# A change to a kernel

A Trainium2 kernel in raw Bass. Each change is traced through the code before it is run; then its result is given, and at the end why.

## The inputs

From the reference program:

~~~python
kernel_name = 'mk_recurrent_d1_jaxref_r4_177763'
_drawn_inputs = setup_inputs
def setup_inputs(seed: int=0):
    np.random.seed(seed)
    _w = jnp.asarray
    def _L0_attn_setup():
        import jax, jax.numpy as jnp
        import numpy as np
        D_INNER = 512
        D_STATE = 16
        DT_RANK = 128
        BATCH = 2
        SEQLEN = 512
        key = jax.random.key(seed)
        ks = jax.random.split(key, 5)
        x = jax.random.normal(ks[0], (BATCH, SEQLEN, D_INNER), dtype=jnp.float32)
        x_proj_w = jax.random.normal(ks[1], (DT_RANK + 2 * D_STATE, D_INNER), dtype=jnp.float32) * (1.0 / np.sqrt(D_INNER))
        dt_proj_w = jax.random.normal(ks[2], (D_INNER, DT_RANK), dtype=jnp.float32) * (1.0 / np.sqrt(DT_RANK))
        dt_proj_b = jax.random.normal(ks[3], (D_INNER,), dtype=jnp.float32) * 0.1
        a_init = jnp.broadcast_to(jnp.arange(1, D_STATE + 1, dtype=jnp.float32)[None, :], (D_INNER, D_STATE))
        A_log = jnp.log(a_init)
        D_param = jnp.ones((D_INNER,), dtype=jnp.float32)
        return {'x': x, 'x_proj_w': x_proj_w, 'dt_proj_w': dt_proj_w, 'dt_proj_b': dt_proj_b, 'A_log': A_log, 'D_param': D_param}
    _L0_attn_in = _L0_attn_setup()
    def _L0_ffn_setup():
        import jax, jax.numpy as jnp
        import numpy as np
        N, S, D = (8, 512, 512)
        O = 512
        E = 8
        K = 2
        key = jax.random.key(seed)
        ks = jax.random.split(key, 5)
        scale_in = 1.0 / np.sqrt(D)
        x = jax.random.normal(ks[0], (N, S, D), dtype=jnp.float32)
        gate_w = jax.random.uniform(ks[1], (D, E), dtype=jnp.float32, minval=-scale_in, maxval=scale_in)
        gate_b = jax.random.uniform(ks[2], (E,), dtype=jnp.float32, minval=-scale_in, maxval=scale_in)
        expert_w = jax.random.uniform(ks[3], (E, D, O), dtype=jnp.float32, minval=-scale_in, maxval=scale_in)
        expert_b = jax.random.uniform(ks[4], (E, O), dtype=jnp.float32, minval=-scale_in, maxval=scale_in)
        return {'x': x, 'gate_w': gate_w, 'gate_b': gate_b, 'expert_w': expert_w, 'expert_b': expert_b}
    _L0_ffn_in = _L0_ffn_setup()
    _d = {'L0_attn_x': _L0_attn_in['x'], 'L0_attn_x_proj_w': _L0_attn_in['x_proj_w'], 'L0_attn_dt_proj_w': _L0_attn_in['dt_proj_w'], 'L0_attn_dt_proj_b': _L0_attn_in['dt_proj_b'], 'L0_attn_A_log': _L0_attn_in['A_log'], 'L0_attn_D_param': _L0_attn_in['D_param'], 'L0_ffn_gate_w': _L0_ffn_in['gate_w'], 'L0_ffn_gate_b': _L0_ffn_in['gate_b'], 'L0_ffn_expert_w': _L0_ffn_in['expert_w'], 'L0_ffn_expert_b': _L0_ffn_in['expert_b']}
    _x0 = _d['L0_attn_x']
    _d['L0_attn_x'] = jax.random.normal(jax.random.fold_in(jax.random.key(seed), 1), (16, 512, 512), dtype=_x0.dtype)
    del _x0
    return _d
def setup_inputs(seed=0):
    import zlib
    import numpy as np
    out = dict(_drawn_inputs(seed))
    spreads = {'L0_attn_D_param': (1.0, 0.2)}
    factors = {}
    for name, (base, spread) in spreads.items():
        noise = np.random.default_rng([zlib.crc32(name.encode()), seed]).standard_normal(out[name].shape)
        drawn = base * np.exp(spread * noise) if base else spread * noise
        out[name] = jnp.asarray(drawn.astype(out[name].dtype))
    for name, factor in factors.items():
        out[name] = (out[name] * factor).astype(out[name].dtype)
    return out
~~~

## The kernel

This version passes the check below. Parts that the changes do not touch are left out, as marked.

~~~python
from contextlib import ExitStack
import concourse.bass as bass
from concourse import mybir
ALU = mybir.AluOpType
ACT = mybir.ActivationFunctionType
AXIS = mybir.AxisListType
F32 = mybir.dt.float32
F32R = mybir.dt.float32r
U32 = mybir.dt.uint32
P = 128
LN_EPS = 1e-5
DA_BANKS = 3
D_SLOTS = 4
QUAD = 4
STEPS = {2: "Z1", 9: "Z2", 16: "NT0", 18: "NT1", 20: "NT2", 22: "NT3", 24: "NX0", 26: "NX1", 28: "Z3",
         35: "NK", 40: "NR", 41: "NS", 46: "NZ0"}
LEAD_STEPS = ["NT0", "NT1", "NT2", "NT3", "NX0", "NX1", "NR", "NS", "NZ0", "NK"]
ORDER = list(STEPS.values())
COPY_LAG = 6
DELTA_LAG = 10
DVE_LAG = 6
STATS_AT = 2
ROOT_AT = 8
NEWTON_AT = 8
APPLY_AT = 11
GATE_AT = 32
RANK_AT = 38
XD_AT = 11
XD_ADD_AT = 1
POOL_C = (1, 2, 1, 1, 1, 1, 1, 1, 2, 1, 1, 1, 1, 1, 2, 2)
TILES = 15
TILE_AT = {8 + (i * 36) // 10: i for i in range(TILES)}
TURN_LEAD = 4
EVAC_LAG = 1
RELU_LAG = 7
SIG_AT = (29, 31, 45, 47)
OUT_AT = (28, 31, 44, 47)
FIRST_AT = {3: (0, 1), 4: (2, 3)}
SECOND_AT = {5: (0, 1), 6: (2, 3)}
SCATTER_AT = {10: (0, 1), 11: (2, 3, 4), 12: (5, 6, 7)}
STORE_LAG = RELU_LAG + 1
ROWS_AT = (57, 60)
FIRST_ROWS_AT = (5, 6)
def build(nc, x, xw, dw, db, alog, dpar, gw, gb, ew, eb, out):
    B, T, D = x.shape
    R = dw.shape[0]
    N = alog.shape[2]
    E = gw.shape[1]
    DT, TT = D // P, T // P
    UNITS = DT * N
    NQ = N // QUAD
    QUADS = DT * NQ
    PROJ = R + 2 * N + E
    BLK = 2 * TT
    WRING = 3
    CONST = 5 + TILES + E
    CONST_P = CONST + E + 4
    ND = [QUAD - c for c in POOL_C]
    DVE_C = sum(ND)
    ctx = ExitStack()
    with ctx:
        def sb(name, shape, dt=F32):
            return ctx.enter_context(nc.sbuf_tensor(name, shape, dt))
        def psum(name, shape):
            return ctx.enter_context(nc.psum_tensor(name, shape, F32))
        def sem(name):
            return ctx.enter_context(nc.semaphore(name))
        bc_dram = nc.dram_tensor("bc_rows", (B, 2 * N * T), F32, kind="Internal").ap()
        xs_dram = [nc.dram_tensor(f"xs_rows{i}", (TILES * P, D), F32, kind="Internal").ap() for i in range(2)]
        ys_dram = [nc.dram_tensor(f"ys_rows{i}", (TILES * P, D), F32, kind="Internal").ap() for i in range(2)]
        scan_ps = psum("scan_ps", [P, DA_BANKS, T])
        y_ps = psum("y_ps", [P, 2, TT, P])
        xt_ps = psum("xt_ps", [P, DT, P])
        z_ps = psum("z_ps", [P, D])
        proj_ps = psum("proj_ps", [P, T])
        ident = sb("ident", [P, P])
# ... lines 77 to 88 left out
        gb_sb = sb("gb_sb", [P, E])
        eb_sb = sb("eb_sb", [P, D], F32R)
        w_sb = sb("w_sb", [P, WRING, DT, D])
        xn = sb("xn", [P, TT, D])
        stats = sb("stats", [P, TT, 6])
# ... lines 94 to 126 left out
        expert_u = sb("expert_u", [P, 2, TILES], U32)
        expert_hot = sb("expert_hot", [P, 2, TILES], F32R)
        row_f = sb("row_f", [P, BLK])
        row_u = sb("row_u", [P, 2, BLK], U32)
        xs = sb("xs", [P, 2, D])
        xsT = sb("xsT", [P, 2, DT, P])
        r_sb = sb("r_sb", [P, 2, D])
        acc = sb("acc", [P, TT, D])
# ... lines 135 to 137 left out
        x_in = sem("x_in")
        w_in = [sem(f"w_in{r}") for r in range(WRING)]
        b_in = [sem(f"b_in{q}") for q in range(NQ)]
        c_in = [sem(f"c_in{q}") for q in range(NQ)]
        xo_in = [sem("xo_in0"), sem("xo_in1")]
        xs_in = [sem("xs_in0"), sem("xs_in1")]
# ... lines 144 to 185 left out
        xst_ready = sem("xst_ready")
        z_done = sem("z_done")
        r_ready = sem("r_ready")
        sig_step = sem("sig_step")
        sig_ready = sem("sig_ready")
        out_step = sem("out_step")
        out_sum = sem("out_sum")
        def from_start(count):
            return max(count, 0) if isinstance(count, int) else count
        def is_last(b):
            return isinstance(b, int) and b == B - 1
        def is_first(b):
            return isinstance(b, int) and b == 0
        def step_no(b, name):
            if b is None:
                return LEAD_STEPS.index(name)
            order = [s for s in ORDER if s[0] != "N"] if is_last(b) else ORDER
            return b * len(ORDER) + (len(LEAD_STEPS) + order.index(name))
        def next_step(b, name):
            return step_no(None, name) if is_first(b) else step_no(b - 1, name)
        def delta_step(b, dt):
            return next_step(b, "NZ0") if dt == 0 else step_no(b, f"Z{dt}")
        def back(j, ring):
            return ring if j >= ring else j + UNITS - max(i for i in range(UNITS) if i % ring == j)
        def on_dve(j):
            return j % QUAD < ND[j // QUAD]
        def dve_no(b, j):
            return b * DVE_C + (sum(ND[:j // QUAD]) + j % QUAD)
        def quad_no(b, q):
            return b * QUADS + q
        def tile_no(b, i):
            return b * TILES + i
        def in_ring(pair, par, i):
            return pair * TILES + (par * TILES + i) // 2
        block = ctx.enter_context(nc.Block())
        def over_batches(eng, body):
            body(0, 0, 0)
            body(1, 1, 0)
            with eng.Fori(1, B // 2 - 1) as i:
                body(i * 2, 0, i)
                body(i * 2 + 1, 1, i)
            body(B - 2, 0, B // 2 - 1)
            body(B - 1, 1, B // 2 - 1)
        @block.sync
        def _(sp):
            def load_x(b):
                if b > 0:
                    sp.wait_ge(proj_done, next_step(b - 1, "NT3") + 1)
                    sp.wait_ge(sorted_st, b * BLK * 16)
                sp.dma_start(xn[:], x[b].rearrange("(t p) d -> p t d", p=P)).then_inc(x_in, 16)
            def zero_rows(i):
                for t in range(0, TILES, TT):
                    n = min(TT, TILES - t)
                    sp.dma_start(xs_dram[i][t * P:(t + n) * P, :].rearrange("(t p) d -> p t d", p=P),
                                 acc[:, 0:n, :]).then_inc(zero_st, 16)
            def send_bc(b):
                sp.wait_ge(proj_used, next_step(b, "NS") + 1)
                sp.dma_start(bc_dram[bass.ds(b, 1), :].rearrange("a (r t) -> (a r) t", t=T),
                             bc_row[:]).then_inc(bc_out, 16)
            def load_bc(b, q, which):
                dst, s, base = (b_sb, b_in, 0) if which == "b" else (c_sb, c_in, N * T)
                src = bc_dram[bass.ds(b, 1), base + q * QUAD * T:base + (q + 1) * QUAD * T]
                src = src.rearrange("a f -> (a f)").partition_broadcast(P)
                sp.dma_start(dst[:, q * QUAD:(q + 1) * QUAD, :].rearrange("p n t -> p (n t)"),
                             src).then_inc(s[q], 16)
            def next_b(b, q):
                sp.wait_ge(dbx_ready, quad_no(b, QUADS - NQ + q) + 1)
                load_bc(b + 1, q, "b")
            def next_c(b, q):
                sp.wait_ge(pp_ready, quad_no(b, QUADS - NQ + q) + 1)
                load_bc(b + 1, q, "c")
            def load_w(b, i):
                g = tile_no(b, i)
                sp.wait_ge(tiles_ready, b + 1)
                sp.wait_ge(z_done, from_start(g - WRING + 1))
                e = sp.value_load(expert_u[0:1, b % 2, i:i + 1], min_val=0, max_val=E - 1)
                sp.dma_start(w_sb[:, i % WRING], ew[bass.ds(e, 1)].rearrange("a (c k) o -> k (a c) o", k=P)
                             ).then_inc(w_in[i % WRING], 16)
            def load_xo(b, tt):
                sp.wait_ge(out_sum, from_start(b * TT + tt - 1))
                sp.dma_start(xo[:, tt % 2], x[b, tt * P:(tt + 1) * P, :]).then_inc(xo_in[tt % 2], 16)
            def store_out(b, tt):
                sp.wait_ge(out_sum, b * TT + tt + 1)
                sp.dma_start(out[b, tt * P:(tt + 1) * P, :], acc[:, tt]).then_inc(out_st[tt], 16)
            load_x(0)
            for dst, src in ((xwg_sb[:, :, 0:R + 2 * N], xw.rearrange("(c k) r -> k c r", k=P)), (dw_sb[:], dw),
                             (db_sb[:], db), (a_sb[:], alog), (dpar_sb[:], dpar),
                             (xwg_sb[:, :, R + 2 * N:], gw.rearrange("(c k) e -> k c e", k=P)),
                             (gb_sb[:], gb.rearrange("a e -> (a e)").partition_broadcast(P)),
                             (s_sb[0:E, 0, 0, :], eb), (s_sb[32:32 + E, 0, 0, :], eb)):
                sp.dma_start(dst, src).then_inc(w_const, 16)
            sp.wait_ge(acc_zero, 1)
            zero_rows(0)
            send_bc(0)
            sp.wait_ge(bc_out, 16)
            for q in range(NQ):
                load_bc(0, q, "b")
                load_bc(0, q, "c")
            zero_rows(1)
            load_w(0, 0)
            load_w(0, 1)
            load_x(1)
            for b in range(B):
                nxt = b < B - 1
                for i in range(TILES):
                    if i + 2 < TILES:
                        load_w(b, i + 2)
                    elif nxt:
                        load_w(b + 1, i + 2 - TILES)
                    if b > 0:
                        if i < NQ - 1:
                            next_c(b - 1, i + 1)
                        if i == 4:
                            load_xo(b - 1, 0)
                            load_xo(b - 1, 1)
                        if i == 9:
                            store_out(b - 1, 0)
                            load_xo(b - 1, 2)
                            store_out(b - 1, 1)
                            load_xo(b - 1, 3)
                        if i == 12:
                            store_out(b - 1, 2)
                    if nxt:
                        if i == 11:
                            send_bc(b + 1)
                        if i == 12:
                            sp.wait_ge(bc_out, (b + 2) * 16)
                            next_b(b, 0)
                        if i == 13:
                            next_b(b, 1)
                            if b > 0:
                                store_out(b - 1, 3)
                            if b < B - 2:
                                load_x(b + 2)
                        if i == 14:
                            next_b(b, 2)
                            next_b(b, 3)
                            next_c(b, 0)
            store_out(B - 2, 3)
            for tt in range(TT):
                load_xo(B - 1, tt)
                if tt >= 1:
                    store_out(B - 1, tt - 1)
            store_out(B - 1, TT - 1)
            for tt in range(TT):
                sp.wait_ge(out_st[tt], B * 16)
        @block.gpsimd
        def _(pool):
            nc.gpsimd.memset(ident[:], 0.0).then_inc(const_p, 1)
            nc.gpsimd.memset(pick_f[:], 0.0).then_inc(const_p, 1)
            nc.gpsimd.memset(tri[:], 1.0).then_inc(const_p, 1)
            nc.gpsimd.memset(ones[:], 1.0).then_inc(const_p, 1)
            nc.gpsimd.memset(seg[:], 1.0).then_inc(const_p, 1)
            for i in range(TILES):
                nc.gpsimd.memset(iota[:, i:i + 1], float(i)).then_inc(const_p, 1)
            for e in range(E):
                nc.gpsimd.memset(thr[:, e:e + 1], float(e * P)).then_inc(const_p, 1)
            pool.wait_ge(const_p, CONST)
            for e in range(E):
                nc.gpsimd.memset(seg[:, e * BLK:e * BLK + 1], 0.0).then_inc(const_p, 1)
            nc.gpsimd.affine_select(out=ident[:], in_=ident[:], compare_op=ALU.not_equal, fill=1.0,
                                    base=0, pattern=[[-1, P]], channel_multiplier=1).then_inc(const_p, 1)
            nc.gpsimd.affine_select(out=tri[:], in_=tri[:], compare_op=ALU.is_gt, fill=0.0,
                                    base=0, pattern=[[1, P]], channel_multiplier=-1).then_inc(const_p, 1)
            nc.gpsimd.affine_select(out=pick_f[:], in_=pick_f[:], compare_op=ALU.not_equal, fill=1.0,
                                    base=0, pattern=[[-1, E]], channel_multiplier=1).then_inc(const_p, 1)
            pool.wait_ge(const_p, CONST + E + 3)
            nc.gpsimd.affine_select(out=pick_f[:], in_=pick_f[:], compare_op=ALU.not_equal, fill=1.0,
                                    base=-32, pattern=[[-1, E]], channel_multiplier=1).then_inc(const_p, 1)
            def dbx_quad(b, j):
                dt, q = j // NQ, j % NQ
                if q == 0:
                    pool.wait_ge(u_ready, b * DT + dt + 1)
                if dt == 0:
                    pool.wait_ge(b_in[q], (b + 1) * 16)
                pool.wait_ge(scanned, from_start((quad_no(b, j) - 1) * QUAD))
                nc.gpsimd.tensor_tensor(dbx[:, j % 2], b_sb[:, q * QUAD:(q + 1) * QUAD, :],
                                        u_sb[:, dt % 2, :].unsqueeze(1).to_broadcast([P, QUAD, T]),
                                        ALU.mult).then_inc(dbx_ready, 1)
            def times_c_quad(b, q):
                no = quad_no(b, q)
                if q < NQ:
                    pool.wait_ge(c_in[q], (b + 1) * 16)
                pool.wait_ge(scanned, (no + 1) * QUAD)
                pool.wait_ge(p_ready, dve_no(b, q * QUAD + ND[q] - 1) + 1)
                pool.wait_ge(pp_used, from_start(no - 1))
                n = (q % NQ) * QUAD + ND[q]
                nc.gpsimd.tensor_tensor(pp_sb[:, q % 2, 0:POOL_C[q]], h_sb[:, q % 2, 0:POOL_C[q]],
                                        c_sb[:, n:n + POOL_C[q], :], ALU.mult).then_inc(pp_ready, 1)
            def scatter(b, par, blks):
                if 0 in blks:
                    pool.wait_ge(rows_ready, b + 1)
                    pool.wait_ge(xn_ready, (b + 1) * TT)
                    pool.wait_ge(xt_done, from_start((b - 1) * TILES))
                    pool.wait_ge(zero_st, 2 * 4 * 16)
                    nc.gpsimd.tensor_tensor(pool_pad[:, 0:1], ones[:, 0:1], ones[:, 0:1], ALU.mult)
                for blk in blks:
                    nc.gpsimd.indirect_dma_start(
                        xs_dram[par], bass.IndirectOffsetOnAxis(ap=row_u[:, par, blk:blk + 1], axis=0),
                        xn[:, blk % TT, :], None).then_inc(sorted_st, 16)
            def gather_first(b, par, pair, tts):
                if 0 in tts:
                    pool.wait_ge(ys_out[0], in_ring(pair, par, TILES + 1) * 16)
                    pool.wait_ge(ys_out[1], in_ring(pair, par, TILES) * 16)
                for tt in tts:
                    pool.wait_ge(out_st[tt], b * 16)
                nc.gpsimd.tensor_tensor(pool_pad[:, 1 + tts[0] // 2:2 + tts[0] // 2], ones[:, 0:1], ones[:, 0:1], ALU.mult)
                for tt in tts:
                    nc.gpsimd.indirect_dma_start(
                        acc[:, tt, :], None, ys_dram[par],
                        bass.IndirectOffsetOnAxis(ap=row_u[:, par, tt:tt + 1], axis=0)).then_inc(acc_in[tt], 16)
            def gather_second(b, par, tts):
                for tt in tts:
                    pool.wait_ge(acc_in[tt], b * 32 + 16)
                nc.gpsimd.tensor_tensor(pool_pad[:, 3 + tts[0] // 2:4 + tts[0] // 2], ones[:, 0:1], ones[:, 0:1], ALU.mult)
                for tt in tts:
                    nc.gpsimd.indirect_dma_start(
                        acc[:, tt, :], None, ys_dram[par],
                        bass.IndirectOffsetOnAxis(ap=row_u[:, par, TT + tt:TT + tt + 1], axis=0),
                        compute_op=ALU.add).then_inc(acc_in[tt], 16)
            def batch(b, par, pair):
                before = pair if par else pair - 1
                for j in range(QUADS):
                    dbx_quad(b, j)
                    if is_first(b) and j == 1:
                        scatter(0, 0, range(BLK))
# ... lines 412 to 428 left out
        def _(act):
            def ln_root(b):
                act.wait_ge(bn_done, b * 8 + 3)
                nc.scalar.activation(rstd[:], vpe[:], ACT.Ln).then_inc(ln_act, 1)
                act.wait_ge(ln_act, b * 2 + 1)
                nc.scalar.activation(rstd[:], rstd[:], ACT.Exp, scale=-0.5).then_inc(ln_act, 1)
            def ln_apply(b, tt):
                act.wait_ge(bn_done, (b + 1) * 8)
                nc.scalar.activation(xn[:, tt, :], xn[:, tt, :], ACT.Identity, scale=rstd[:, tt:tt + 1],
                                     bias=shift[:, tt:tt + 1]).then_inc(xn_ready, 1)
            def copy_t(b, par, dt, no):
                act.wait_ge(proj_done, no + 1)
                if dt == 0:
                    act.wait_ge(u_ready, from_start((b - 1) * DT))
                    act.wait_ge(xd_ready, from_start((b - 1) * DT))
                nc.scalar.activation(xT[:, par, dt, :], proj_ps[:], ACT.Copy).then_inc(proj_used, 1)
            def copy_tok(b, pair, no):
                act.wait_ge(proj_done, no + 1)
                act.wait_ge(hot_ready, b)
                nc.scalar.activation(tok[:, 2 * pair:2 * pair + 2, :],
                                     proj_ps[:, 0:2 * PROJ].rearrange("p (t r) -> p t r", r=PROJ),
                                     ACT.Copy).then_inc(proj_used, 1)
            def copy_dun(no):
                act.wait_ge(proj_done, no + 1)
                nc.scalar.activation(dun[:], proj_ps[:], ACT.Copy).then_inc(proj_used, 1)
            def copy_bc(b, no):
                act.wait_ge(proj_done, no + 1)
                act.wait_ge(bc_out, b * 16)
                nc.scalar.activation(bc_row[:], proj_ps[0:2 * N, :], ACT.Copy).then_inc(proj_used, 1)
            def softplus(b, dt, no):
                k = b * DT + dt
                act.wait_ge(proj_done, no + 1)
                act.wait_ge(dbx_ready, from_start((k - 1) * NQ))
                bias = db_sb[:, dt:dt + 1]
                exp_part = u_sb[:, dt % 2, :]
                nc.scalar.activation(exp_part, proj_ps[:], ACT.Abs, bias=bias).then_inc(sp_step, 1)
                nc.scalar.activation(proj_ps[:], proj_ps[:], ACT.Relu, bias=bias).then_inc(sp_max, 1)
                act.wait_ge(sp_step, k * 2 + 1)
                nc.scalar.activation(exp_part, exp_part, ACT.Exp, scale=-1.0).then_inc(sp_step, 1)
                act.wait_ge(sp_step, k * 2 + 2)
                nc.scalar.activation(exp_part, exp_part, ACT.Ln, bias=1.0).then_inc(sp_ready, 1)
            def keep_delta(b, dt):
                act.wait_ge(u_ready, b * DT + dt + 1)
                nc.scalar.activation(delta[:, dt % 2, :], proj_ps[:], ACT.Copy).then_inc(proj_used, 1)
            def times_d(b, par, dt):
                act.wait_ge(proj_used, next_step(b, f"NT{dt}") + 1)
                act.wait_ge(xd_used, b * DT + dt)
                nc.scalar.activation(xD[:], xT[:, par, dt, :], ACT.Copy,
                                     scale=dpar_sb[:, dt:dt + 1]).then_inc(xd_ready, 1)
# ... lines 478 to 490 left out
            def copy_y(b, par, dt):
                k = b * DT + dt
                act.wait_ge(p_used, dve_no(b, dt * N + N - QUAD + ND[dt * NQ + NQ - 1] - 1) + 1)
                act.wait_ge(pp_used, (k + 1) * NQ)
                act.wait_ge(out_sum, from_start((b - 1) * TT))
                nc.scalar.activation(s_sb[:, par, :, dt * P:(dt + 1) * P], y_ps[:, dt % 2],
                                     ACT.Copy).then_inc(y_used, 1)
            def keep_turned(b, par, i):
                g = tile_no(b, i)
                act.wait_ge(xt_done, g + 1)
                act.wait_ge(z_done, from_start(g - 1))
                nc.scalar.activation(xsT[:, (par * TILES + i) % 2], xt_ps[:], ACT.Copy).then_inc(xst_ready, 1)
            def tile_relu(b, par, pair, i):
                slot = (par * TILES + i) % 2
                act.wait_ge(z_done, tile_no(b, i) + 1)
                act.wait_ge(ys_out[slot], in_ring(pair, par, i) * 16)
                nc.scalar.activation(r_sb[:, slot], z_ps[:], ACT.Relu, scale=0.5).then_inc(r_ready, 1)
            def load_rows(b, par, i):
                slot = (par * TILES + i) % 2
                act.wait_ge(xt_done, from_start(tile_no(b, i) - 1))
                if i < 2:
                    act.wait_ge(sorted_st, (b + 1) * BLK * 16)
                nc.scalar.dma_start(xs[:, slot], xs_dram[par][i * P:(i + 1) * P, :]).then_inc(xs_in[slot], 16)
            def store_rows(b, par, i):
                slot = (par * TILES + i) % 2
                act.wait_ge(r_ready, tile_no(b, i) + 1)
                if i == 0:
                    for tt in range(TT):
                        act.wait_ge(acc_in[tt], from_start((b - 1) * 32))
                nc.scalar.dma_start(ys_dram[par][i * P:(i + 1) * P, :], r_sb[:, slot]).then_inc(ys_out[slot], 16)
            def sigmoid(b, tt, copied):
                act.wait_ge(y_used, copied)
                c = b * TT * 2 + tt * 2
                z = y_ps[:, tt // 2].rearrange("p t q -> p (t q)")
                act.wait_ge(acc_in[tt], (b + 1) * 32)
                act.wait_ge(out_sum, from_start(b * TT + tt))
                nc.scalar.activation(z, acc[:, tt], ACT.Exp, scale=-1.0).then_inc(sig_step, 1)
                act.wait_ge(sig_step, c + 1)
                nc.scalar.activation(z, z, ACT.Ln, bias=1.0).then_inc(sig_step, 1)
                act.wait_ge(sig_step, c + 2)
                nc.scalar.activation(z, z, ACT.Exp, scale=-1.0).then_inc(sig_ready, 1)
# ... lines 532 to 548 left out
            def batch(b, par, pair):
                nxt = not is_last(b)
                for j in range(UNITS):
# ... lines 552 to 578 left out
                    if j % N == XD_AT and j // N < DT - 1:
                        times_d(b, par, j // N + 1)
                    if j - EVAC_LAG in TILE_AT:
                        keep_turned(b, par, TILE_AT[j - EVAC_LAG])
                        if TILE_AT[j - EVAC_LAG] + 2 < TILES:
                            load_rows(b, par, TILE_AT[j - EVAC_LAG] + 2)
                    if j in FIRST_ROWS_AT and is_first(b):
                        load_rows(0, 0, FIRST_ROWS_AT.index(j))
                    if j in ROWS_AT and nxt:
                        load_rows(b + 1, 1 - par, ROWS_AT.index(j))
                    if j - RELU_LAG in TILE_AT:
                        tile_relu(b, par, pair, TILE_AT[j - RELU_LAG])
                    if j - RELU_LAG + UNITS in TILE_AT and not is_first(b):
                        tile_relu(b - 1, 1 - par, pair if par else pair - 1, TILE_AT[j - RELU_LAG + UNITS])
                    if j - STORE_LAG in TILE_AT:
                        store_rows(b, par, TILE_AT[j - STORE_LAG])
                    if j - STORE_LAG + UNITS in TILE_AT and not is_first(b):
                        store_rows(b - 1, 1 - par, TILE_AT[j - STORE_LAG + UNITS])
                    if j % N == 12:
                        if j >= N:
# ... lines 599 to 605 left out
            for j in range(STORE_LAG + 1):
                if j < RELU_LAG and j - RELU_LAG + UNITS in TILE_AT:
                    tile_relu(B - 1, 1, B // 2 - 1, TILE_AT[j - RELU_LAG + UNITS])
                if j < STORE_LAG and j - STORE_LAG + UNITS in TILE_AT:
                    store_rows(B - 1, 1, TILE_AT[j - STORE_LAG + UNITS])
            copy_y(B - 1, 1, DT - 1)
            for tt in range(TT):
                sigmoid(B - 1, tt, B * DT)
        @block.vector
        def _(dve):
            def ln_stats(b, tt):
                dve.wait_ge(x_in, (b + 1) * 16)
                nc.vector.bn_stats(stats[:, tt, :], xn[:, tt, :]).then_inc(bn_done if tt == TT - 1 else bn_part, 1)
            def ln_var(b):
                dve.wait_ge(bn_part, (b + 1) * (TT - 1))
                dve.wait_ge(bn_done, b * 8 + 1)
                nc.vector.memset(pad[:], 0.0)
                for tt in range(TT):
                    last = nc.vector.bn_aggr(mv[:, tt, :], stats[:, tt, :])
                last.then_inc(bn_done, 1)
                dve.wait_ge(bn_done, b * 8 + 2)
                nc.vector.tensor_scalar(vpe[:], mv[:, :, 1], LN_EPS, None, ALU.add).then_inc(bn_done, 1)
# ... lines 628 to 640 left out
            def delta_u(b, par, dt):
                k = b * DT + dt
                dve.wait_ge(sp_ready, k + 1)
                dve.wait_ge(sp_max, k + 1)
                nc.vector.tensor_tensor(proj_ps[:], proj_ps[:], u_sb[:, dt % 2, :], ALU.add).then_inc(d_sum, 1)
                dve.wait_ge(d_sum, k + 1)
                dve.wait_ge(proj_used, next_step(b, f"NT{dt}") + 1)
                nc.vector.tensor_tensor(u_sb[:, dt % 2, :], proj_ps[:], xT[:, par, dt, :],
                                        ALU.mult).then_inc(u_ready, 1)
            GATE_CHAIN = 5
            def gate(b):
                dve.wait_ge(proj_used, next_step(b, "NX1") + 1)
                c = b * GATE_CHAIN
                nc.vector.tensor_tensor(logit[:], tok[:, :, R + 2 * N:],
                                        gb_sb[:].unsqueeze(1).to_broadcast([P, TT, E]), ALU.add).then_inc(gate_step, 1)
                dve.wait_ge(gate_step, c + 1)
                nc.vector.memset(pad[:], 0.0)
# ... lines 658 to 667 left out
                dve.wait_ge(gate_step, c + 4)
                nc.vector.tensor_tensor(hot[:, :, 0:TT], iota[:, 0:E].unsqueeze(2).to_broadcast([P, E, TT]),
                                        topf[:, :, 0].unsqueeze(1).to_broadcast([P, E, TT]),
                                        ALU.is_equal).then_inc(gate_step, 1)
                nc.vector.tensor_tensor(hot[:, :, TT:BLK], iota[:, 0:E].unsqueeze(2).to_broadcast([P, E, TT]),
                                        topf[:, :, 1].unsqueeze(1).to_broadcast([P, E, TT]),
                                        ALU.is_equal).then_inc(hot_ready, 1)
            RANK_CHAIN = 9
            def rank(b, par):
# ... lines 677 to 683 left out
                dve.wait_ge(rank_step, c + 1)
                nc.vector.tensor_tensor(over[:], by_expert[:, :, BLK - 1].unsqueeze(2).to_broadcast([P, E, E]),
                                        thr[:].unsqueeze(1).to_broadcast([P, E, E]), ALU.is_gt).then_inc(rank_step, 1)
                dve.wait_ge(rank_step, c + 2)
                nc.vector.tensor_reduce(tiles_of[:], over[:], AXIS.X, ALU.add).then_inc(rank_step, 1)
# ... lines 689 to 692 left out
                nc.vector.tensor_tensor(tiles_from[:], tiles_to[:], tiles_of[:], ALU.subtract).then_inc(rank_step, 1)
                nc.vector.tensor_tensor(upto[:], tiles_to[:].unsqueeze(1).to_broadcast([P, TILES, E]),
                                        iota[:].unsqueeze(2).to_broadcast([P, TILES, E]), ALU.is_le
                                        ).then_inc(rank_step, 1)
                dve.wait_ge(rank_step, c + 5)
                nc.vector.scalar_tensor_tensor(place[:], tiles_from[:].unsqueeze(2).to_broadcast([P, E, BLK]),
                                               float(P), by_expert, ALU.mult, ALU.add).then_inc(rank_step, 1)
                dve.wait_ge(rank_step, c + 7)
# ... lines 701 to 709 left out
                nc.vector.tensor_copy(expert_u[:, par, :], expert_f[:]).then_inc(tiles_ready, 1)
                nc.vector.tensor_scalar(expert_hot[:, par, :], expert_f[:], pidx[:, 0:1], None,
                                        ALU.is_equal).then_inc(ehot_ready, 1)
                dve.wait_ge(place_hot, b + 1)
# ... lines 714 to 732 left out
            def times_c(b, j):
                dt, n = j // N, j % N
                u = b * UNITS + j
                dve.wait_ge(scanned, u + 1)
                if dt == 0 and n % QUAD == 0:
                    dve.wait_ge(c_in[n // QUAD], (b + 1) * 16)
                dve.wait_ge(p_used, from_start(dve_no(b, j) - D_SLOTS + 1))
                nc.vector.tensor_tensor(p_sb[:, dve_no(0, j) % D_SLOTS, :], scan_ps[:, j % DA_BANKS, :], c_sb[:, n, :],
                                        ALU.mult).then_inc(p_ready, 1)
            def combine(b, par, tt):
                c = b * TT * 2 + tt * 2
                z = y_ps[:, tt // 2].rearrange("p t q -> p (t q)")
                dve.wait_ge(sig_ready, b * TT + tt + 1)
                dve.wait_ge(acc_in[tt], (b + 1) * 32)
                nc.vector.tensor_tensor(z, z, acc[:, tt], ALU.mult).then_inc(out_step, 1)
                dve.wait_ge(y_used, (b + 1) * DT)
                dve.wait_ge(out_step, c + 1)
                nc.vector.tensor_tensor(z, z, s_sb[:, par, tt], ALU.mult).then_inc(out_step, 1)
                dve.wait_ge(out_step, c + 2)
                dve.wait_ge(xo_in[tt % 2], (b * 2 + tt // 2 + 1) * 16)
                nc.vector.tensor_tensor(acc[:, tt], z, xo[:, tt % 2], ALU.add).then_inc(out_sum, 1)
            nc.vector.memset(acc[:], 0.0).then_inc(acc_zero, 1)
            for tt in range(TT):
                ln_stats(0, tt)
            ln_var(0)
            ln_newton(0)
            dve.wait_ge(a_exp, 1)
            nc.vector.tensor_scalar(a_sb[:], a_sb[:], -1.0, None, ALU.mult).then_inc(a_ready, 1)
            dve.wait_ge(const_p, CONST_P)
            nc.vector.scalar_tensor_tensor(pick_f[:], iota[:, 0:E], 1.0, pick_f[:], ALU.add, ALU.mult).then_inc(eb_step, 1)
            nc.vector.memset(eb_sb[:].bitcast(F32), 0.0).then_inc(eb_step, 1)
            dve.wait_ge(eb_step, 2)
            dve.wait_ge(w_const, 9 * 16)
            nc.vector.tensor_reduce(pidx[:], pick_f[:], AXIS.X, ALU.add).then_inc(eb_step, 1)
            for lo in (0, 32):
                nc.vector.tensor_copy(eb_sb[lo:lo + E, :], s_sb[lo:lo + E, 0, 0, :]).then_inc(eb_step, 1)
            dve.wait_ge(eb_step, 5)
            nc.vector.tensor_scalar(pidx[:], pidx[:], -1.0, None, ALU.add).then_inc(eb_step, 1)
            nc.vector.tensor_tensor(eb_sb[32:32 + E, :], s_sb[32:32 + E, 0, 0, :], eb_sb[32:32 + E, :].bitcast(F32),
                                    ALU.subtract).then_inc(eb_step, 1)
            delta_u(0, 0, 0)
            gate(0)
            dve.wait_ge(eb_step, 7)
            rank(0, 0)
            def batch(b, par, pair):
                nxt = not is_last(b)
                for j in range(UNITS):
                    scan(b, j)
                    if nxt:
                        if j in (STATS_AT, STATS_AT + 1):
                            ln_stats(b + 1, 2 * (j - STATS_AT))
                            ln_stats(b + 1, 2 * (j - STATS_AT) + 1)
                        if j == STATS_AT + 2:
                            ln_var(b + 1)
                        if j == NEWTON_AT:
                            ln_newton(b + 1)
                        if j == GATE_AT:
                            gate(b + 1)
                        if j == RANK_AT:
                            rank(b + 1, 1 - par)
                    name = STEPS.get(j - DVE_LAG)
                    if name and name[0] == "Z":
                        delta_u(b, par, int(name[1]))
                    if name == "NZ0" and nxt:
                        delta_u(b + 1, 1 - par, 0)
                    if j in OUT_AT and not is_first(b):
                        combine(b - 1, 1 - par, OUT_AT.index(j))
                    if j >= 1 and on_dve(j - 1):
                        times_c(b, j - 1)
            over_batches(dve, batch)
            for tt in range(TT):
                combine(B - 1, 1, tt)
        @block.tensor
        def _(pe):
            def bank_free(no):
                pe.wait_ge(proj_used, no)
            def turn_x(b, dt, no):
                bank_free(no)
                if dt == 0:
                    pe.wait_ge(xn_ready, (b + 1) * TT)
                for tt in range(TT):
                    last = nc.tensor.matmul(proj_ps[:, tt * P:(tt + 1) * P], xn[:, tt, dt * P:(dt + 1) * P],
                                            ident[:], start=True, stop=True, is_transpose=True)
                last.then_inc(proj_done, 1)
            def x_proj_gate(par, half, no):
                bank_free(no)
                for tt in (2 * half, 2 * half + 1):
                    for c in range(DT):
                        last = nc.tensor.matmul(proj_ps[:, (tt % 2) * PROJ:(tt % 2 + 1) * PROJ],
                                                xT[:, par, c, tt * P:(tt + 1) * P], xwg_sb[:, c, :],
                                                start=(c == 0), stop=(c == DT - 1))
                last.then_inc(proj_done, 1)
            def turn_tok(lo, hi, no):
                bank_free(no)
                for tt in range(TT):
                    last = nc.tensor.matmul(proj_ps[0:hi - lo, tt * P:(tt + 1) * P], tok[:, tt, lo:hi],
                                            ident[:], start=True, stop=True, is_transpose=True)
                last.then_inc(proj_done, 1)
            def count_rows(b, no):
                bank_free(no)
                pe.wait_ge(hot_ready, b + 1)
                flat = hot[:].rearrange("p e k -> p (e k)")
                nc.tensor.matmul(proj_ps[:, 0:E * BLK], tri[:], flat, start=True, stop=True)
                nc.tensor.matmul(proj_ps[:, E * BLK:2 * E * BLK], ones[:, 0:1].to_broadcast([P, P]), flat,
                                 start=True, stop=True).then_inc(proj_done, 1)
            def dt_proj(dt, no):
                bank_free(no)
                nc.tensor.matmul(proj_ps[:], dw_sb[:, dt * P:(dt + 1) * P], dun[:],
                                 start=True, stop=True).then_inc(proj_done, 1)
            def turn_rows(b, par, pair, i):
                g = tile_no(b, i)
                slot = (par * TILES + i) % 2
                pe.wait_ge(xs_in[slot], (in_ring(pair, par, i) + 1) * 16)
                pe.wait_ge(xst_ready, g)
                for c in range(DT):
                    last = nc.tensor.matmul(xt_ps[:, c, :], xs[:, slot, c * P:(c + 1) * P], ident[:],
                                            start=True, stop=True, is_transpose=True)
                last.then_inc(xt_done, 1)
            def tile(b, par, i):
                g = tile_no(b, i)
                slot = (par * TILES + i) % 2
                pe.wait_ge(xst_ready, g + 1)
                pe.wait_ge(w_in[i % WRING], (b * (TILES // WRING) + i // WRING + 1) * 16)
                if i == 0:
                    pe.wait_ge(ehot_ready, b + 1)
                pe.wait_ge(r_ready, g)
                for c in range(DT):
                    nc.tensor.matmul(z_ps[:], xsT[:, slot, c, :], w_sb[:, i % WRING, c, :],
                                     start=(c == 0), stop=False)
                nc.tensor.matmul(z_ps[:], expert_hot[:, par, i:i + 1].to_broadcast([P, P]), eb_sb[:],
                                 start=False, stop=True).then_inc(z_done, 1)
            def add_y(b, j):
                dt, n = j // N, j % N
                k = b * DT + dt
                y = y_ps[:, dt % 2]
                if n == 0:
                    pe.wait_ge(y_used, from_start(k - 1))
                    if dt >= 2:
                        pe.wait_ge(out_sum, from_start(b * TT - TT + 2 * (dt - 1)))
                pe.wait_ge(p_ready, dve_no(b, j) + 1)
                slot = dve_no(0, j) % D_SLOTS
                for tt in range(TT):
                    last = nc.tensor.matmul(y[:, tt, :], p_sb[:, slot, tt * P:(tt + 1) * P], ident[:],
                                            start=(n == 0 and tt == 0), stop=False, is_transpose=True,
                                            skip_group_check=True)
                last.then_inc(p_used, 1)
                if n == XD_ADD_AT:
                    pe.wait_ge(xd_ready, k + 1)
                    for tt in range(TT):
                        last = nc.tensor.matmul(y[:, tt, :], xD[:, tt * P:(tt + 1) * P], ident[:],
                                                start=False, stop=False, is_transpose=True,
                                                skip_group_check=True)
                    last.then_inc(xd_used, 1)
            def add_y_quad(b, q):
                y = y_ps[:, (q // NQ) % 2]
                pe.wait_ge(pp_ready, quad_no(b, q) + 1)
                for i in range(POOL_C[q]):
                    for tt in range(TT):
                        last = nc.tensor.matmul(y[:, tt, :], pp_sb[:, q % 2, i, tt * P:(tt + 1) * P], ident[:],
                                                start=False, stop=(q % NQ == NQ - 1 and i == POOL_C[q] - 1),
                                                is_transpose=True, skip_group_check=True)
                last.then_inc(pp_used, 1)
            def steps_for(name, b, par, no):
                if name[:2] == "NT":
                    turn_x(b, int(name[2]), no)
                elif name[:2] == "NX":
                    x_proj_gate(par, int(name[2]), no)
                elif name == "NR":
                    turn_tok(0, R, no)
                elif name == "NS":
                    turn_tok(R, R + 2 * N, no)
                elif name == "NK":
                    count_rows(b, no)
                elif name == "NZ0":
                    dt_proj(0, no)
            pe.wait_ge(const_p, CONST_P)
            pe.wait_ge(eb_step, 7)
            for name in LEAD_STEPS:
                if name == "NX0":
                    pe.wait_ge(w_const, 9 * 16)
                steps_for(name, 0, 0, step_no(None, name))
            def batch(b, par, pair):
                for j in range(UNITS):
                    name = STEPS.get(j)
                    if name and name[0] == "N":
                        if not is_last(b):
                            steps_for(name, b + 1, 1 - par, step_no(b, name))
                    elif name:
                        dt_proj(int(name[1]), step_no(b, name))
                    if j + TURN_LEAD in TILE_AT:
                        turn_rows(b, par, pair, TILE_AT[j + TURN_LEAD])
                    if j in TILE_AT:
                        tile(b, par, TILE_AT[j])
                    if on_dve(j):
                        add_y(b, j)
                    if j % QUAD == 2:
                        q = j // QUAD - 2
                        if q >= 0:
                            add_y_quad(b, q)
                        elif not is_first(b):
                            add_y_quad(b - 1, q + QUADS)
            over_batches(pe, batch)
            for q in (QUADS - 2, QUADS - 1):
                add_y_quad(B - 1, q)
_SHAPES = {"out": (16, 512, 512)}
def kernel(L0_attn_x, L0_attn_x_proj_w, L0_attn_dt_proj_w, L0_attn_dt_proj_b, L0_attn_A_log, L0_attn_D_param,
           L0_ffn_gate_w, L0_ffn_gate_b, L0_ffn_expert_w, L0_ffn_expert_b):
    import numpy as np
    import concourse.bacc as bacc
    from concourse import mybir as mb
    from concourse.bass_utils import run_bass_kernel_spmd
    def lay(a):
        return np.ascontiguousarray(a)
    def by_tile(a):
        a = np.asarray(a)
        return lay(np.moveaxis(a.reshape(a.shape[0] // 128, 128, *a.shape[1:]), 0, 1))
    arrays = {
        "x": lay(L0_attn_x),
        "xw": lay(np.asarray(L0_attn_x_proj_w).T),
        "dw": lay(np.asarray(L0_attn_dt_proj_w).T),
        "db": by_tile(L0_attn_dt_proj_b),
        "alog": by_tile(L0_attn_A_log),
        "dpar": by_tile(L0_attn_D_param),
        "gw": lay(L0_ffn_gate_w),
        "gb": lay(np.asarray(L0_ffn_gate_b).reshape(1, -1)),
        "ew": lay(L0_ffn_expert_w),
        "eb": lay(L0_ffn_expert_b),
    }
    nc = bacc.Bacc("TRN2", target_bir_lowering=False, num_devices=1, dynamic_dma_scratch_size=4096)
    args = [nc.dram_tensor(f"in_{n}", a.shape, mb.dt.from_np(a.dtype), kind="ExternalInput").ap()
            for n, a in arrays.items()]
    out = nc.dram_tensor("out", _SHAPES["out"], mb.dt.float32, kind="ExternalOutput").ap()
    build(nc, *args, out)
    r = run_bass_kernel_spmd(nc, [{f"in_{n}": a for n, a in arrays.items()}], core_ids=[0])
    return r.results[0]["out"]
~~~

## The check

Each version is built for the chip and then run in the instruction-level simulator with its race detector on. The run must end, and the outputs must be finite and agree with the reference within bounds. A version can fail by a data race, a semaphore race, a deadlock, NaN or inf, wrong values, a read of memory that it has not written, or a refusal by the build. The simulator fills memory that was never written with NaN and refuses most reads of bytes that still belong to an earlier tile. The race detector takes semaphore waits and drains, with what follows from them, as order. Queue order serves between TensorE's matmuls and transposes, except in the row-tile case below; on another engine it does not order a compute instruction's write after an earlier compute instruction's read, whatever the distance. It also counts as data races, when nothing orders them, two engines on one PSUM bank and 32-partition quadrant, reads included; two matmuls from different row tiles of one tiling mode into one bank and quadrant; and two Pool instructions in which different Q7 cores both read or both write the same 16 partitions, the cores being counted from each operand's start partition. A wait on an engine's compute instruction covers its earlier compute instructions. Most reads of SBUF or PSUM bytes last written under another tensor's name are refused, padding included.

## Change 1, to the kernel above

~~~diff
--- before.py
+++ after.py
@@ -848,19 +848,24 @@
                     last = nc.tensor.matmul(xt_ps[:, c, :], xs[:, slot, c * P:(c + 1) * P], ident[:],
                                             start=True, stop=True, is_transpose=True)
                 last.then_inc(xt_done, 1)
-            def tile(b, par, i):
+            def tile(b, par, i, part):
                 g = tile_no(b, i)
                 slot = (par * TILES + i) % 2
+                if part == 1:
+                    for c in (DT - 2, DT - 1):
+                        nc.tensor.matmul(z_ps[:], xsT[:, slot, c, :], w_sb[:, i % WRING, c, :], start=False, stop=False,
+                                         skip_group_check=True)
+                    nc.tensor.matmul(z_ps[:], expert_hot[:, par, i:i + 1].to_broadcast([P, P]), eb_sb[:],
+                                     start=False, stop=True, skip_group_check=True).then_inc(z_done, 1)
+                    return
                 pe.wait_ge(xst_ready, g + 1)
                 pe.wait_ge(w_in[i % WRING], (b * (TILES // WRING) + i // WRING + 1) * 16)
                 if i == 0:
                     pe.wait_ge(ehot_ready, b + 1)
                 pe.wait_ge(r_ready, g)
-                for c in range(DT):
-                    nc.tensor.matmul(z_ps[:], xsT[:, slot, c, :], w_sb[:, i % WRING, c, :],
-                                     start=(c == 0), stop=False)
-                nc.tensor.matmul(z_ps[:], expert_hot[:, par, i:i + 1].to_broadcast([P, P]), eb_sb[:],
-                                 start=False, stop=True).then_inc(z_done, 1)
+                for c in (0, 1):
+                    nc.tensor.matmul(z_ps[:], xsT[:, slot, c, :], w_sb[:, i % WRING, c, :], start=(c == 0), stop=False,
+                                     skip_group_check=True)
             def add_y(b, j):
                 dt, n = j // N, j % N
                 k = b * DT + dt
@@ -922,7 +927,9 @@
                     if j + TURN_LEAD in TILE_AT:
                         turn_rows(b, par, pair, TILE_AT[j + TURN_LEAD])
                     if j in TILE_AT:
-                        tile(b, par, TILE_AT[j])
+                        tile(b, par, TILE_AT[j], 0)
+                    if j - 1 in TILE_AT:
+                        tile(b, par, TILE_AT[j - 1], 1)
                     if on_dve(j):
                         add_y(b, j)
                     if j % QUAD == 2:
~~~

### Trace

1. The diff, in order.
   - `tile` gains `part`. Part 1 issues chunks `c` = 2, 3 and the `expert_hot`/`eb_sb` matmul into `z_ps`, then `.then_inc(z_done, 1)`. It has no waits.
   - Part 0 keeps the waits on `xst_ready`, `w_in`, `ehot_ready` and `r_ready`, then issues chunks 0 and 1 with no increment.
   - All five matmuls gain `skip_group_check=True`.
   - In the TensorE `batch`, part 0 runs at `j in TILE_AT` and part 1 at `j - 1 in TILE_AT`, before that iteration's `add_y`.

2. Indices. `TILE_AT` has keys 8, 11, 15, 18, 22, 26, 29, 33, 36, 40, 44, 47, 51, 54, 58. Part 1 therefore runs at 9, 12, 16, 19, ..., 48, 52, 55, 59. Gaps are 3 or 4, so a part 1 always precedes the next part 0. The last, 59, is below `UNITS` = 4*16 = 64, so no tile is left half done, and `z_done` still rises 15 per batch.

3. Does anything clear or overwrite the open sum in `z_ps`? The PSUM tensors take 3 + 2 + 1 + 1 + 1 = 8 banks, and `z_ps` has one to itself. Between the parts TensorE writes `y_ps` and, through a step, `proj_ps`. The Trainium skill (PSUM page) says a first matmul clears written-bits only over its own bank and the quadrants written. Chunk 0 has `start=True` and chunks 1 to 3 and the bias matmul have `start=False`, so all five accumulate. This closes.

4. Can an operand be overwritten between the parts?
   - `xsT` slot g%2 is rewritten by `keep_turned` of tile g+2, which waits `z_done` >= g+1, now the increment of part 1's last matmul.
   - `w_sb[:, i % WRING]` is reloaded for tile g+3 after `z_done` >= g+1, the same increment.
   - `z_ps` is read by `tile_relu` after `z_done` >= g+1. The next part 0 waits `r_ready` for that read.
   - `expert_hot[:, par]` is rewritten two batches later, in `rank`, partly left out. TensorE reaches that rank's `count_rows` at j = 35, after part 1 at 59 of the older batch; the printed part does not show `rank`'s own wait.
   The operands and dtypes are those of the old matmuls, so legality is unchanged.

5. The late `z_done` is the remaining question: does any TensorE wait between part 0 and part 1 depend on that same increment? TensorE items between them are `add_y(b, J)`, possibly `add_y_quad` at J, and the step at J+1. Steps at J+1 exist for J = 8 (Z2 at 9), J = 15 (NT0 at 16) and J = 40 (NS at 41).

6. Steps against ScalarE. Z2 at 9 needs `proj_used` from Z1, by the lag constants around ScalarE iteration 2+10 = 12; relu of tile 0 is at 8+7 = 15, later. NT0 at 16 needs Z2's drain near 19; relu of tile 2 is at 22. NS at 41 needs NR's copy near 46; relu of tile 9 is at 47. These dispatch lines are left out, but the constants show no cycle. `keep_turned` needs only tiles up to g-2. No fault appears here.

7. The other consumer of `z_done` is `load_w` on the SP queue, which blocks everything behind it. With `b` >= 1, the SP loop issues:
   - i = 0: `load_w(b, 2)` waits `z_done` >= 15b + 2 - 2 = 15b; then `next_c(b-1, 1)`.
   - i = 1: `load_w(b, 3)` waits `z_done` >= 15b + 3 - 2 = 15b + 1; then `next_c(b-1, 2)`.
   - i = 2: `load_w(b, 4)` waits 15b + 2; then `next_c(b-1, 3)`.
   So the C rows of quad 2 for batch b are loaded only after tile 0 of batch b has raised `z_done`.

8. Who needs quad 2's C rows first? On VectorE, `times_c(b, 8)` has dt = 0, n = 8, n % 4 = 0, so it runs `dve.wait_ge(c_in[n // QUAD], (b + 1) * 16)` on `c_in[2]`. `POOL_C[2]` is 1, so `ND[2]` = 3 and `on_dve(8)` is true. Its product raises `p_ready`, and TensorE's `add_y(b, 8)` waits `pe.wait_ge(p_ready, dve_no(b, j) + 1)`.

9. Order on TensorE in batch b = 1. Old: j = 8 issued the whole tile 0 with `z_done`, then `add_y(1, 8)`. New: j = 8 issues part 0 without an increment, then `add_y(1, 8)`, and only j = 9 issues part 1. Values: `load_w(1, 3)` has g = 18 and waits `z_done` >= 16; after batch 0 and without part 1 of tile (1, 0) it stands at 15.

10. The cycle in batch 1:
   - part 1 of tile (1, 0) is behind `add_y(1, 8)` in TensorE's queue;
   - `add_y(1, 8)` waits `p_ready` from `times_c(1, 8)`;
   - `times_c(1, 8)` waits `c_in[2]` >= 32, and only the initial load has given 16;
   - the second load, in `next_c(0, 2)`, is behind `load_w(1, 3)` on SP;
   - `load_w(1, 3)` waits `z_done` >= 16, which only part 1 of tile (1, 0) gives.
   Could another increment break it? `c_in[2]` is raised only by `load_bc`, and `p_ready` only by `times_c`; VectorE's later products are queued behind the blocked one. Nothing does.

11. Neighbouring places. Batch 0 is free: all C quads were loaded before the loop. Quad 1 in batch 1 needs only `z_done` >= 15, given by part 1 at j = 59 of batch 0. Quad 3 needs tile 1, whose part 1 at j = 12 comes before `add_y(b, 12)`; that would have closed.

12. Weighing. Data order and accumulation close on `z_done` at the last matmul. The five-link wait in batch 1 has no timing dependence and occurs on every schedule, before any output comparison. The forecast is that the run stops, with TensorE, VectorE and SP waiting on each other.

Verdict before the run: it deadlocks (chance of passing: 3 in 100).

### Result

The version deadlocked.

~~~text
DeadlockException: Deadlock detected!
simulate(): machine quiescent with 45 timeline(s) still parked — deadlock:
  core 0 I-13230: parked on SemWait { wait: SyncWait { sync_type: semaphore, id: 160, ant_name: Some("p_ready"), wait_mode: sem_ge_imm, wait_value: Some(50), wait_reg: None }, receive_overhead_ns: 29 }
  core 0 I-394: parked on SemWait { wait: SyncWait { sync_type: semaphore, id: 167, ant_name: Some("z_done"), wait_mode: sem_ge_imm, wait_value: Some(16), wait_reg: None },
~~~

## Trying a fix

Step 10 found it: `p_ready` >= 50 is `add_y(1, 8)` (`DVE_C` 44, plus 5, plus 1), and `z_done` >= 16 is `load_w(1, 3)`. The repair tried here frees `next_c(0, 2)` from that wait; issuing it first keeps the split whole.

~~~diff
--- before.py
+++ after.py
@@ -289,4 +289,6 @@
                 nxt = b < B - 1
                 for i in range(TILES):
+                    if b > 0 and i < NQ - 1:
+                        next_c(b - 1, i + 1)
                     if i + 2 < TILES:
                         load_w(b, i + 2)
@@ -294,6 +296,4 @@
                         load_w(b + 1, i + 2 - TILES)
                     if b > 0:
-                        if i < NQ - 1:
-                            next_c(b - 1, i + 1)
                         if i == 4:
                             load_xo(b - 1, 0)
~~~

Quad 2's C rows now wait only for `z_done` >= 15b and for `pp_ready` of older quads. TensorE consumes those quads by j = 6, before tile 0, so the moved waits should not close a cycle. The `pp_ready` wait still protects `c_sb`, since Pool first waits for VectorE's reads. `load_w(b, 3)` and `load_w(b, 4)` wait for more, but serve j = 18 and 22. The left-out dispatch lines and a fault hidden until now remain the risk. Chance of passing: 88 in 100.

The patched version passed the check.

The passing run confirms that issuing `next_c` first ends the deadlock, in the simulator only; it was not run on a chip. This cures the fault and keeps the split. The forecast's "wait only for" is false: every wait earlier in SP's queue counts too, such as `sorted_st` in `load_x`. The price: each of `load_w(b, 2)`, which the forecast omits, `load_w(b, 3)` and `load_w(b, 4)` now follows one more `pp_ready` wait than before, for quad 13, 14 and 15 in turn.

## Why change 1 failed

The deciding rule is that each stream stops at its first unmet wait, whatever stands behind it; the printed code gives the order in each stream. Before the change the same SP order was safe, because the whole tile, with its `z_done`, was issued at j = 8 ahead of `add_y(b, j)`. The Trainium skill (debugging hangs) lists an unsatisfiable set of semaphore waits as a cause of a hang, so a chip would hang too; not run.

The trace in hindsight. The forecast before the run was right. Steps 7 to 10 decided it, and they hold. The wait on `z_done` for 16 fits `load_w(1, 3)`, though `tile_relu` of tile 0 and `keep_turned` of tile 2 in batch 1 wait for the same count. The excerpt does not print the middle links, `times_c(1, 8)` and `next_c(0, 2)`; they follow from the printed code, and the patched version, which issues `next_c(0, 2)` ahead of `load_w(1, 3)`, bears them out.

Step 6 rested on left-out ScalarE dispatch lines and the lag constants. Step 4 left `rank`'s own wait open. The deadlock does not settle either doubt; the patched version keeps the split tile and passes the same check.

To carry over. When a semaphore increment is moved later on one queue, list every wait on it, and for each waiter, on whatever queue, check whether it or anything queued behind it (here a load on SP) feeds, directly or through other queues, an instruction now ahead of the increment.
